# A change to a kernel

A Trainium2 kernel in raw Bass. Each change is traced through the code before it is run; then its result is given, and at the end why.

## The inputs

From the reference program:

~~~python
kernel_name = 'mk_vit_tower_cls_d1_tok_img1024_r4_5435bf'
~~~

The reference program's inputs, by name, type and shape:

~~~text
x: float32 [8, 256, 64, 2]
cls_tok: float32 [1, 1, 256]
L0_tok_log_dt: float32 [256]
L0_tok_inv_A_real: float32 [256, 64]
L0_tok_A_imag: float32 [256, 64]
L0_tok_B_ri: float32 [256, 64, 2]
L0_attn_Wq: float32 [256, 256]
L0_attn_Wk: float32 [256, 256]
L0_attn_Wv: float32 [256, 512]
L0_attn_Wg: float32 [256, 512]
L0_attn_gk_w1: float32 [256, 16]
L0_attn_gk_w2: float32 [16, 256]
L0_attn_gk_b2: float32 [256]
L0_attn_g_norm_w: float32 [128]
L0_attn_Wo: float32 [512, 256]
L0_ffn_gate_w: float32 [8, 256]
L0_ffn_w1: float32 [8, 512, 256]
L0_ffn_w2: float32 [8, 256, 512]
L0_ffn_w3: float32 [8, 512, 256]
~~~

## The kernel

This version passes the check below. Parts that the changes do not touch are left out, as marked.

~~~python
from contextlib import ExitStack
import math
import numpy as np
import concourse.bass as bass
from concourse import mybir
F32 = mybir.dt.float32
I32 = mybir.dt.int32
U32 = mybir.dt.uint32
ALU = mybir.AluOpType
ACT = mybir.ActivationFunctionType
P = 128
BATCH = 8
TOK = 256
D = 256
N_STATE = 64
HEADS = 4
DK = 64
DV = 128
# ... lines 19 to 21 left out
SUB = 32
NSUB = P // SUB
GATE_NORM = 16.0
EPS = 1e-5
E = 8
FF = 512
EW = 2 * 2 * FF + FF // P * D
TILES = BATCH * CH
REGION = BATCH * TOK + P + 8
SPARE = E * REGION
WEIGHTS = 10
XW = D + 2
ROW0 = TOK + 1
SINK = BATCH * ROW0
PAIRED = 2 * (BATCH * TOK + 1)
SLOTS = -(-((PAIRED + E * (P - 1)) // P) // 2) * 2
PAIRS = TOK // 2
LOW = 8
POW = 64
SHIFTS = D // POW
GROUP = 16
TURNS = PAIRS // GROUP
ROWS = 2 * BATCH * SHIFTS
def stage_kernel(nc, ctx, params, bri, crv, h_rows, first):
    def sb(name, shape, dt=F32):
        return ctx.enter_context(nc.sbuf_tensor(name, shape, dt))
    def sem(name):
        return ctx.enter_context(nc.semaphore(name))
    logs = sb("logs", [P, 3, PAIRS])
    b_in = sb("b_in", [P, 2, PAIRS])
    c_in = sb("c_in", [P, 2, PAIRS, BATCH])
# ... lines 53 to 60 left out
    low = sb("low", [P, 2, PAIRS, LOW])
    lt = sb("lt", [P, 2, 2, PAIRS, 4])
    wsrc = sb("wsrc", [P, SHIFTS, 2, PAIRS])
    w = sb("w", [P, 3, PAIRS, SHIFTS])
# ... lines 65 to 74 stand in the diff
    xzero = sem("xzero")
    v_step = sem("v_step")
# ... lines 77 to 93 stand in the diff
                    half = ROWS // 2
                    src = k_sb[u][par * half:(par + 1) * half]
                    dst = h_rows[bass.ds(t * 2 * GROUP + par, GROUP, step=2)] \
                        .rearrange("j c (a b) -> (c a) j b", b=POW)
                    sp.dma_start(dst, src).then_inc(k_stored[u], 16)
            with sp.Fori(0, TURNS // 2) as i:
                for u in range(2):
                    turn(2 * i + u, u)
            for u in range(2):
                sp.wait_ge(k_stored[u], 16 * TURNS)
        @block.vector
        def _(dve):
            count = [0]
            def link(ins):
# ... lines 108 to 114 stand in the diff
            link(nc.vector.tensor_scalar(ek[:], et[:], -big, -126.0, ALU.add, ALU.max))
            hi = 0.693359375
            link(nc.vector.scalar_tensor_tensor(er[:], ek[:], -hi, lg, ALU.mult, ALU.add))
            link(nc.vector.scalar_tensor_tensor(er[:], ek[:], hi - math.log(2.0), er[:], ALU.mult, ALU.add))
            link(nc.vector.tensor_scalar(et[:], ek[:], 127.0, 2.0 ** 23, ALU.add, ALU.mult))
            link(nc.vector.tensor_copy(ei[:], et[:]))
            link(nc.vector.tensor_scalar(ep[:], er[:], 1.0 / math.factorial(7), None, ALU.mult))
            for k in range(6, 0, -1):
                link(nc.vector.scalar_tensor_tensor(ep[:], ep[:], 1.0 / math.factorial(k), er[:], ALU.add, ALU.mult))
            link(nc.vector.scalar_tensor_tensor(ek[:], ep[:], 1.0, ei[:].bitcast(F32), ALU.add, ALU.mult))
# ... lines 125 to 127 left out
            link(nc.vector.tensor_scalar(tmp[:, 0], a, 1.0, None, ALU.add))
            link(nc.vector.tensor_tensor(tmp[:, 0], tmp[:, 0], tmp[:, 0], ALU.mult))
            link(nc.vector.tensor_tensor(tmp[:, 1], b, b, ALU.mult))
            link(nc.vector.tensor_tensor(tmp[:, 0], tmp[:, 0], tmp[:, 1], ALU.add))
            link(nc.vector.reciprocal(tmp[:, 0], tmp[:, 0]))
            link(nc.vector.tensor_tensor(tmp[:, 2], a, a, ALU.mult))
            link(nc.vector.tensor_tensor(tmp[:, 2], tmp[:, 2], tmp[:, 1], ALU.add))
            link(nc.vector.tensor_scalar(tmp[:, 2], tmp[:, 2], -1.0, 1.0, ALU.mult, ALU.add))
# ... lines 136 to 143 left out
            def times(out_re, out_im, p, q, zr, zi, src, op_im=ALU.add, neg=False):
                nc.vector.tensor_tensor(p, src, zr, ALU.mult).then_inc(chain, 1)
                count[0] += 1
                link(nc.vector.tensor_tensor(q, src, zi, ALU.mult))
# ... lines 148 to 153 stand in the diff
            for dst, src, k in ((1, 0, 6), (2, 0, 7), (3, 1, 7)):
                zr = zp[:, k, 0].unsqueeze(1).to_broadcast([P, 2, PAIRS])
                zi = zp[:, k, 1].unsqueeze(1).to_broadcast([P, 2, PAIRS])
                times(wsrc[:, dst, 0], wsrc[:, dst, 1], tmp[:, 0:2], tmp[:, 2:4], zr, zi, wsrc[:, src])
# ... lines 158 to 168 left out
            def turn(t, u, first):
                base = t * per_turn
                js = bass.ds(t * GROUP, GROUP)
                if not first:
                    dve.wait_ge(products_done, t - 1)
                nc.vector.tensor_copy(v[u][:, :, :, 0:LOW], low[:, :, js, :]).then_inc(v_step, 1)
                dve.wait_ge(v_step, base + 1)
                done = 1
                for k in (3, 4, 5):
                    n = 2 ** k
                    zr = zp[:, k, 0, js].unsqueeze(1).unsqueeze(3).to_broadcast([P, 2, GROUP, n])
                    zi = zp[:, k, 1, js].unsqueeze(1).unsqueeze(3).to_broadcast([P, 2, GROUP, n])
                    p, q = vt[:, 0, :, :, 0:n], vt[:, 1, :, :, 0:n]
                    nc.vector.tensor_tensor(p, v[u][:, :, :, 0:n], zr, ALU.mult).then_inc(v_step, 1)
                    nc.vector.tensor_tensor(q, v[u][:, :, :, 0:n], zi, ALU.mult).then_inc(v_step, 1)
                    done += 2
                    dve.wait_ge(v_step, base + done)
                    nc.vector.tensor_tensor(v[u][:, 0, :, n:2 * n], p[:, 0], q[:, 1], ALU.subtract).then_inc(v_step, 1)
                    last = nc.vector.tensor_tensor(v[u][:, 1, :, n:2 * n], p[:, 1], q[:, 0], ALU.add)
                    last.then_inc(v_step, 1)
# ... lines 189 to 194 stand in the diff
                for u in range(2):
# ... lines 196 to 235 stand in the diff
                for j in range(GROUP):
                    for r in range(2):
                        last = nc.tensor.matmul(k_ps[u][:, j], x[u][:, r, j], v[u][:, r, j],
                                                start=(r == 0), stop=(r == 1))
                last.then_inc(products_done, 1)
            for u in range(2):
# ... lines 242 to 254 stand in the diff
                    act.wait_ge(k_stored[u], 16 * (t - u))
                nc.scalar.copy(k_sb[u][:], k_ps[u][:]).then_inc(k_copied, 1)
            for u in range(2):
                turn(u, u, True)
# ... lines 259 to 261 left out
class Steps:
    def __init__(self, eng, sem, base=0, apart=None):
        self.eng, self.sem, self.base, self.n, self.apart = eng, sem, base, 0, apart
    def mark(self, ins):
        ins.then_inc(self.sem, 1)
        self.n += 1
    def wait(self):
        self.eng.wait_ge(self.sem, self.base + self.n)
    def wait_apart(self):
        self.wait()
        self.eng.sem_inc(self.apart, 1)
    def link(self, ins):
        self.mark(ins)
        self.wait()
class Shared:
    def __init__(self, nc, ctx):
        def sb(name, shape, dt=F32):
            return ctx.enter_context(nc.sbuf_tensor(name, shape, dt))
# ... lines 280 to 291 left out
        self.before = sb("before", [P, P])
# ... lines 293 to 295 left out
        self.pad = sb("pad", [P, XW])
# ... lines 297 to 307 left out
class ClassToken:
    def __init__(self, nc, ctx, sh, ins):
        def sb(name, shape, dt=F32):
            return ctx.enter_context(nc.sbuf_tensor("c_" + name, shape, dt))
        def sem(name):
            return ctx.enter_context(nc.semaphore("c_" + name))
        self.nc, self.sh, self.ins = nc, sh, ins
        self.cls = sb("cls", [P, 2])
        self.neg_mean, self.var, self.rstd = (sb(n, [P, 2]) for n in ("neg_mean", "var", "rstd"))
# ... lines 317 to 319 left out
        self.cols = sb("cols", [P, 2 + 2 + HEADS])
# ... lines 321 to 325 left out
        self.half = sb("half", [P, HEADS])
        self.sums, self.proj, self.vrow, self.rows = (ctx.enter_context(nc.psum_tensor("c_" + n, [P, 512], F32))
                                                      for n in ("sums", "proj", "vrow", "rows"))
        self.cls_in = sem("cls_in")
        self.made, self.pool_chain, self.act_chain = sem("made"), sem("pool_chain"), sem("act_chain")
        self.pe_did, self.act_did, self.pool_did = sem("pe_did"), sem("act_did"), sem("pool_did")
        self.weights_count = 0
    def sync(self, sp):
        sp.dma_start(self.cls[:], self.ins["cls"]).then_inc(self.cls_in, 16)
    def load_weights(self, sp):
        sh, ins = self.sh, self.ins
        wide = lambda name: ins[name].rearrange("(k p) n -> p k n", p=P)
        pairs = [(sh.wq, wide("Wq")), (sh.wk, wide("Wk")), (sh.wv, wide("Wv")), (sh.wg, wide("Wg")), (sh.wo, wide("Wo")),
                 (sh.gw1, wide("gk_w1")), (sh.gw2, ins["gk_w2"]), (sh.gb2, ins["gk_b2"]), (sh.gnorm, ins["gnorm"]),
                 (sh.gate, ins["gate"])]
# ... lines 341 to 347 stand in the diff
        nc.gpsimd.memset(self.qk[:], 0.0).then_inc(self.made, 1)
        nc.gpsimd.memset(sh.ident[:], 0.0).then_inc(self.made, 1)
        nc.gpsimd.memset(sh.causal[:], 1.0).then_inc(self.made, 1)
        nc.gpsimd.memset(sh.before[:], 1.0).then_inc(self.made, 1)
        nc.gpsimd.memset(sh.row0[:], 0.0).then_inc(self.made, 1)
# ... lines 353 to 367 stand in the diff
                                pattern=[[1, P]], channel_multiplier=-1).then_inc(self.made, 1)
        nc.gpsimd.affine_select(out=sh.before[:], in_=sh.before[:], compare_op=ALU.is_ge, fill=0.0, base=-1,
                                pattern=[[1, P]], channel_multiplier=-1).then_inc(self.made, 1)
        nc.gpsimd.affine_select(out=sh.row0[:], in_=sh.row0[:], compare_op=ALU.not_equal, fill=1.0, base=0,
# ... lines 372 to 377 left out
        nc.gpsimd.iota(sh.region[:], [[REGION, E]], base=0, channel_multiplier=0,
                       allow_small_or_imprecise_dtypes=True).then_inc(self.made, 1)
        nc.gpsimd.iota(sh.pad[:, D + 1:XW], [[0, 1]], base=SINK, channel_multiplier=1,
                       allow_small_or_imprecise_dtypes=True).then_inc(self.made, 1)
# ... lines 382 to 387 stand in the diff
        root(self.rs[:], self.dots[:, 1], 1.0 / DV, HEADS).then_inc(self.pool_chain, 1)
        pool.wait_ge(self.pool_chain, 3)
        nc.gpsimd.tensor_tensor(self.rs[:], self.rs[:], self.oc[:], ALU.mult).then_inc(self.pool_chain, 1)
        pool.wait_ge(self.pool_chain, 4)
        nc.gpsimd.tensor_tensor(self.rs[:], self.rs[:], self.gate[:], ALU.mult).then_inc(self.pool_did, 1)
        steps[0] = 4
        pool.wait_ge(self.act_did, 12)
# ... lines 395 to 401 stand in the diff
            nc.scalar.activation(self.sq2[:], self.xm[:], ACT.Square).then_inc(self.act_did, 1)
            act.wait_ge(self.pe_did, 2 + 6 * n)
            nc.scalar.activation(self.spill[:], sums(1), ACT.Copy, scale=1.0 / D, accum_out=self.var[:, n:n + 1]).then_inc(self.act_did, 1)
            act.wait_ge(self.pool_did, 2 + 3 * n)
            nc.scalar.activation(out, self.xm[:], ACT.Copy, scale=self.rstd[:, n:n + 1]).then_inc(self.act_did, 1)
# ... lines 407 to 409 left out
        act.wait_ge(self.act_did, 3)
        nc.scalar.copy(self.xb[:], self.xc[:].unsqueeze(2).to_broadcast([P, 2, P])).then_inc(self.act_did, 1)
        act.wait_ge(sh.weights_in, 16 * WEIGHTS)
        st.mark(nc.scalar.activation(sh.wo[:], sh.wo[:], ACT.Copy, scale=sh.gnorm[:]))
        act.wait_ge(self.pe_did, 3)
        st.mark(nc.scalar.mul(self.cols[:, 0:2], self.proj[:, 0:2], DK ** -0.5))
        st.link(nc.scalar.copy(self.cols[:, 2:], self.proj[:, 2:4 + HEADS]))
        act.wait_ge(self.made, 9)
        for t in range(2):
            for par in range(2):
                rows, h = slice(par * DK, (par + 1) * DK), 2 * t + par
                st.mark(nc.scalar.activation(self.qk[rows, h:h + 1], self.cols[rows, t:t + 1], ACT.Copy, scale=self.cols[rows, 2 + t:3 + t]))
        st.wait()
        nc.scalar.sem_inc(self.act_did, 1)
        nc.scalar.activation(self.gate[:], self.proj[:, 8:8 + HEADS], ACT.Silu).then_inc(self.act_did, 1)
        act.wait_ge(self.pe_did, 4)
        nc.scalar.copy(self.dots[:, 0], self.sums[:, 4:4 + HEADS]).then_inc(self.act_did, 1)
        act.wait_ge(self.pool_did, 3)
        nc.scalar.activation(self.sq4[:], self.oc[:], ACT.Square).then_inc(self.act_did, 1)
        act.wait_ge(self.pe_did, 5)
        nc.scalar.copy(self.dots[:, 1], self.sums[:, 8:8 + HEADS]).then_inc(self.act_did, 1)
        act.wait_ge(self.pe_did, 6)
        for t in range(2):
            st.mark(nc.scalar.activation(self.h2[:, t:t + 1], self.proj[:, 12 + t:13 + t], ACT.Identity, bias=self.cls[:, t:t + 1]))
        st.wait()
# ... lines 435 to 440 stand in the diff
        for k in range(2):
            st.mark(nc.scalar.copy(sh.x2c[:, k, 0:D], self.rows[0:1, D:2 * D]))
        st.mark(nc.scalar.copy(sh.sc_cls[0:1], self.proj[0:1, 16:16 + E]))
        act.wait_ge(self.pe_did, 10)
        for t in range(2):
            for par in range(2):
                rows, cols = slice(par * DK, (par + 1) * DK), slice(par * DV, (par + 1) * DV)
                st.mark(nc.scalar.activation(sh.s_cls[rows, t, cols], self.vrow[rows, (2 * t + par) * DV:(2 * t + par + 1) * DV],
                                             ACT.Copy, scale=self.cols[rows, 2 + t:3 + t]))
        st.wait()
    def tensor(self, pe):
        nc, sh = self.nc, self.sh
        def total(out, src):
            return nc.tensor.matmul(out, sh.ones[:], src, start=True, stop=True)
# ... lines 455 to 459 left out
        pe.wait_ge(self.pool_did, 1)
        pe.wait_ge(self.cls_in, 16)
        total(self.sums[:, 0:2], self.cls[:]).then_inc(self.pe_did, 1)
        pe.wait_ge(self.act_did, 1)
        total(self.sums[:, 2:4], self.sq2[:]).then_inc(self.pe_did, 1)
        pe.wait_ge(self.act_did, 3)
# ... lines 466 to 470 left out
        pe.wait_ge(self.act_did, 5)
        total(self.sums[:, 4:4 + HEADS], self.qk[:]).then_inc(self.pe_did, 1)
        pe.wait_ge(self.act_did, 8)
        total(self.sums[:, 8:8 + HEADS], self.sq4[:]).then_inc(self.pe_did, 1)
        pe.wait_ge(self.pool_did, 4)
# ... lines 476 to 480 left out
        pe.wait_ge(self.act_did, 10)
        total(self.sums[:, 12:14], self.h2[:]).then_inc(self.pe_did, 1)
        pe.wait_ge(self.act_did, 11)
        total(self.sums[:, 14:16], self.sq2[:]).then_inc(self.pe_did, 1)
        pe.wait_ge(self.act_did, 13)
        pe.wait_ge(self.made, 20)
        for n, src in enumerate((self.h2, self.x2)):
            for t in range(2):
                nc.tensor.matmul(self.rows[0:1, n * D + t * P:n * D + (t + 1) * P], src[:, t:t + 1], sh.ident[:], start=True, stop=True)
# ... lines 490 to 495 left out
def stage_attention(nc, ctx, sh, bk, h_rows, x_slots, experts, w_dram, out):
    def sb(name, shape, dt=F32):
        return ctx.enter_context(nc.sbuf_tensor("b_" + name, shape, dt))
    def sem(name):
        return ctx.enter_context(nc.semaphore(name))
    xn = sb("xn", [P, CH, D])
    xt = sb("xt", [P, 2, CH * P])
# ... lines 503 to 528 left out
    pad_row = sb("pad_row", [1, E], I32)
# ... lines 530 to 537 left out
    rstd = sb("rstd", [P, CH, 1])
# ... lines 539 to 541 left out
    half = sb("half", [P, HEADS])
# ... lines 543 to 564 left out
    q1_ready, diff_ready, exp_ready, cls_ready, counted = sem("q1_ready"), sem("diff_ready"), sem("exp_ready"), sem("cls_ready"), sem("counted")
    stored = sem("stored")
# ... lines 567 to 576 left out
    def at(b, c):
        return sh.h2[:, bass.ds(CH * b + c, 1)].rearrange("p o d -> p (o d)")
    def schedule(eng, turn):
        turn(-1, 1, True, False, False)
        turn(0, 0, True, True, False)
        with eng.Fori(0, (BATCH - 2) // 2) as i:
            turn(2 * i + 1, 1, True, True, True)
# ... lines 584 to 589 stand in the diff
            for b in range(BATCH):
                src = h_rows[:, b:b + 1, :].rearrange("(c p) o d -> p (c o) d", p=P)
                sp.dma_start(sh.h2[:, CH * b:CH * (b + 1)], src).then_inc(h_in[min(b, 2)], 16)
            sp.dma_start(x_slots[SPARE:SPARE + P], sh.pad[:]).then_inc(stored, 16)
            sp.dma_start(out[SINK:SINK + P], sh.pad[:, 0:D]).then_inc(stored, 16)
            sp.dma_start(out[0:1], sh.h2[0:1, TILES]).then_inc(stored, 16)
            assert E == BATCH
            with sp.Fori(0, BATCH) as b:
                sp.wait_ge(xn_ready, b + 1)
                sp.dma_start(experts[:, bass.ds(b, 1)], w_dram[:, bass.ds(b, 1)]).then_inc(sh.experts_in, 16)
# ... lines 600 to 609 stand in the diff
            def route(st, n, scores):
                for c in range(n):
                    st.mark(nc.vector.max(topc[:, c], scores[:, c]))
                st.wait_apart()
# ... lines 614 to 621 left out
                st.mark(nc.vector.tensor_tensor(hit[:, 0:n], oh[:, 0, 0:n], oh[:, 1, 0:n], ALU.add))
# ... lines 623 to 625 left out
            def weights(st, e, total, out0, out1):
                st.link(nc.vector.tensor_scalar(total, e, 1.0, None, ALU.add))
# ... lines 628 to 636 left out
            def turn(b, u, pre, post, tail):
                w = 1 - u
                total = 62
                st = Steps(dve, dve_step, (b + 1) * total + PRO, apart)
                if pre:
                    dve.wait_ge(h_in[2 if tail else b + 1], 16 * (BATCH - 2) if tail else 16)
# ... lines 643 to 648 left out
                    for c in range(CH):
                        st.mark(nc.vector.tensor_scalar(xn[:, c], at(b + 1, c), mom[:, c, 0:1], rstd[:, c], ALU.subtract, ALU.mult))
# ... lines 651 to 654 left out
                if tail:
                    dve.wait_ge(wo_ps, CH * b)
                    dve.sem_inc(apart, 1)
                    for c in range(CH):
                        st.mark(nc.vector.tensor_tensor(at(b - 1, c), bk[6][:, c * D:(c + 1) * D], at(b - 1, c), ALU.add))
# ... lines 660 to 663 left out
                if post:
                    for c in range(CH):
                        dve.wait_ge(tanh_sb, CH * b + c + 1)
                        st.mark(nc.vector.scalar_tensor_tensor(sg[:, c], sg[:, c], 1.0, bk[4 + c][:], ALU.add, ALU.mult))
                    st.wait()
                    nc.vector.sem_inc(sg_ready, 1)
                if tail:
# ... lines 671 to 678 left out
                    st.mark(nc.vector.tensor_copy(x2[w][:, :, :, D + 1], sh.tok[:, bass.ds(CH * (b - 1), CH)].unsqueeze(1)
                                                  .to_broadcast([P, 2, CH])))
                if post:
# ... lines 682 to 687 left out
                    for t in range(2):
                        for par in range(2):
                            rows, cols = slice(par * DK, (par + 1) * DK), slice(par * DV, (par + 1) * DV)
                            st.mark(nc.vector.scalar_tensor_tensor(
                                s1[rows, t, cols], sh.s_cls[rows, t, cols], pb[rows, CH * t, NSUB:NSUB + 1],
                                bk[2][rows, t * 2 * DV + cols.start:t * 2 * DV + cols.stop], ALU.mult, ALU.add))
                    st.wait()
                    nc.vector.sem_inc(s1_ready, 1)
                if pre:
                    dve.wait_ge(y_ps, b + 2)
                    for t in range(2):
                        st.mark(nc.vector.tensor_scalar(mn[:, t], bk[3][:, t * CH * P:(t + 1) * CH * P], sh.gb2[:, t:t + 1], None,
                                                        ALU.add))
# ... lines 701 to 709 left out
                def gate_out(c):
                    dve.wait_ge(rs_ready, CH * b + c + 1)
                    for h in range(HEADS):
                        cols = slice(h * DV, (h + 1) * DV)
                        st.mark(nc.vector.scalar_tensor_tensor(og[:, c, cols], bk[6 + c][:, cols], rs[:, c, h:h + 1],
                                                               sg[:, c, cols], ALU.mult, ALU.mult))
# ... lines 716 to 719 left out
                if pre:
# ... lines 721 to 724 left out
                    st.link(nc.vector.tensor_tensor_scan(e1[:], sh.keep[:], mn[:].rearrange("p t n -> p (t n)"), 0.0,
                                                         ALU.mult, ALU.add))
# ... lines 727 to 749 left out
                if tail:
# ... lines 751 to 753 left out
                    st.link(nc.vector.tensor_tensor(rank[:], ranks, sh.carry[:].unsqueeze(1).to_broadcast([P, CH, E]), ALU.add))
                    st.mark(nc.vector.tensor_tensor(rank[:, 1], rank[:, 1], counts[:, 0], ALU.add))
                    st.link(nc.vector.tensor_tensor(sh.carry[:], sh.carry[:], counts[:, 0], ALU.add))
                    st.link(nc.vector.tensor_tensor(sh.carry[:], sh.carry[:], counts[:, 1], ALU.add))
# ... lines 758 to 768 left out
            st = Steps(dve, dve_step, 0, apart)
# ... lines 770 to 781 left out
            st.link(nc.vector.tensor_tensor(sh.carry[:], bk[0][:, 32:32 + E], sh.region[:], ALU.add))
# ... lines 783 to 785 left out
            st = Steps(dve, dve_step, PRO + (BATCH + 2) * 62, apart)
            big = 1.5 * 2.0 ** 23
            st.link(nc.vector.tensor_copy(pad_row[:], sh.carry[0:1]))
            nc.vector.sem_inc(counted, 1)
            st.link(nc.vector.tensor_tensor(n_tiles[:], sh.carry[:], sh.region[:], ALU.subtract))
            st.link(nc.vector.tensor_scalar(n_tiles[:], n_tiles[:], 1.0 / P, (P - 1) / (2.0 * P), ALU.mult, ALU.add))
            st.link(nc.vector.tensor_scalar(n_tiles[:], n_tiles[:], big, -big, ALU.add, ALU.add))
            st.link(nc.vector.tensor_tensor_scan(ends[:], sh.ones[:, 0:E], n_tiles[:], 0.0, ALU.mult, ALU.add))
# ... lines 794 to 804 left out
            st.link(nc.vector.scalar_tensor_tensor(tab[:, 3], tab[:, 0], float(REGION), tab[:, 2], ALU.mult, ALU.add))
            st.link(nc.vector.tensor_copy(sh.tabi[:, 0], tab[:, 3]))
        @block.gpsimd
        def _(pool):
            nc.gpsimd.memset(half[:], -0.5).then_inc(kv_zero, 1)
# ... lines 810 to 814 left out
            def inverse_root(st, out, src, scale, eps, n):
                pool.sem_inc(pool_apart, 1)
                st.link(nc.gpsimd.tensor_scalar(out, src, scale, eps, ALU.mult, ALU.add))
                return nc.gpsimd.tensor_tensor(out, out, half[:, 0:n], ALU.pow)
            def root_of_rows(st, b):
                pool.wait_ge(var_ready, b + 1)
                flat = lambda t: t.rearrange("p c o -> p (c o)")
                inverse_root(st, flat(rstd[:]), flat(mom[:, :, 1:2]), 1.0, EPS, CH).then_inc(rstd_ready, 1)
            root_of_rows(Steps(pool, pool_step, 0, pool_apart), 0)
            pool.wait_ge(cls_ready, 1)
            for k in range(2):
                row = pool.value_load(cls_row[0:1, k:k + 1], min_val=0, max_val=(E - 1) * REGION)
                pool.dma_start(x_slots[bass.ds(row, 1), :], sh.x2c[:, k]).then_inc(scattered[k], 16)
            def turn(b, u, pre, post, tail):
                w = 1 - u
                total = 17
                st = Steps(pool, pool_step, (b + 1) * total + 1, pool_apart)
                flat = lambda t: t.rearrange("p c o -> p (c o)")
                if tail:
                    pool.wait_ge(var2_ready, b)
                    inverse_root(st, flat(rstd2[:]), flat(mom2[:, :, 1:2]), 1.0, EPS, CH).then_inc(rstd2_ready, 1)
                if post:
                    for c in range(CH):
                        pool.wait_ge(squared, CH * b + c + 1)
                        inverse_root(st, rs[:, c], ss[:, c], 4.0 / DV, 4.0 * EPS, HEADS).then_inc(rs_ready, 1)
                if pre:
                    pool.wait_ge(qk_used, b + 2)
                    blk = e1[:].rearrange("p (c i s) -> p c i s", i=NSUB, s=SUB)[:, :, :, SUB - 1]
                    pool.sem_inc(pool_apart, 1)
                    st.link(nc.gpsimd.tensor_copy(pb[:, :, 1:2], blk[:, :, 0:1]))
                    for i in range(1, NSUB):
                        st.link(nc.gpsimd.tensor_tensor(pb[:, :, i + 1:i + 2], pb[:, :, i:i + 1], blk[:, :, i:i + 1], ALU.mult))
                    st.mark(nc.gpsimd.tensor_tensor(
                        qs[:].rearrange("p c (i s) -> p c i s", s=SUB), qp[:].rearrange("p (c i s) -> p c i s", i=NSUB, s=SUB),
                        pb[:, :, 0:NSUB].unsqueeze(3).to_broadcast([P, 2 * CH, NSUB, SUB]), ALU.mult))
                    for i in range(2, NSUB + 1):
                        n = (i - 1) * SUB
                        if i < NSUB:
                            dec = blk[:, :, i - 1:i].to_broadcast([P, 2 * CH, n])
                            st.link(nc.gpsimd.tensor_tensor(kv_all[:, i, :, 0:n], kv_all[:, i - 1, :, 0:n], dec, ALU.mult))
                        else:
                            src = kv_all[:, i - 1].rearrange("p (t c) j -> p t c j", c=CH)[:, :, 0, 0:n]
                            dec = blk.rearrange("p (t c) i -> p t c i", c=CH)[:, :, 0, i - 1:i].to_broadcast([P, 2, n])
                            st.link(nc.gpsimd.tensor_tensor(kst[:, :, 0:n], src, dec, ALU.mult))
                    nc.gpsimd.sem_inc(kv_ready, 1)
                if pre:
                    root_of_rows(st, b + 2)
                if tail:
                    pool.wait_ge(routed, b + 1)
                    pool.sem_inc(pool_apart, 1)
                    for c in range(CH):
                        for k in range(2):
                            nc.gpsimd.indirect_dma_start(
                                x_slots, bass.IndirectOffsetOnAxis(ap=posi[w][:, k, c:c + 1], axis=0), x2[w][:, k, c], None) \
                                .then_inc(scattered[w], 16)
                if total - st.n:
                    nc.gpsimd.sem_inc(pool_step, total - st.n)
                assert st.n <= total, st.n
            schedule(pool, turn)
            pool.wait_ge(scattered[0], 16 * 4 * (BATCH // 2) + 16)
            pool.wait_ge(scattered[1], 16 * 4 * (BATCH // 2) + 16)
        @block.scalar
        def _(act):
            def turn(b, u, pre, post, tail):
                total = 11
                st = Steps(act, act_step, (b + 1) * total)
                if pre:
                    act.wait_ge(xt_ps, b + 2)
                    nc.scalar.copy(xt[:], bk[0][:].rearrange("p (k n) -> p k n", k=2)).then_inc(xt_sb, 1)
# ... lines 884 to 900 left out
                if pre:
                    act.wait_ge(mn_ready, b + 2)
                    st.link(nc.scalar.activation(ay[:], mn[:], ACT.Abs))
                    st.link(nc.scalar.activation(ay[:], ay[:], ACT.Exp, scale=-1.0))
# ... lines 905 to 908 left out
                if pre:
                    act.wait_ge(cums_ready, b + 2)
                    nc.scalar.activation(e2[:], e2[:], ACT.Exp, scale=-1.0 / GATE_NORM)
                    nc.scalar.activation(e3[:], e3[:], ACT.Exp, scale=1.0 / GATE_NORM)
                    nc.scalar.activation(e1[:], e1[:], ACT.Exp, scale=1.0 / GATE_NORM).then_inc(exps_ready, 1)
# ... lines 914 to 924 left out
                if pre:
                    act.wait_ge(qk_used, b + 2)
                    for par in range(2):
                        rows = slice(par * DK, (par + 1) * DK)
                        nc.scalar.copy(q1[rows, par].rearrange("p c j -> p (c j)"), qp[rows]).then_inc(q1_ready, 1)
                    for c in range(CH):
                        act.wait_ge(g_ps, CH * (b + 1) + c + 1)
                        nc.scalar.activation(sg[:, c], bk[4 + c][:], ACT.Tanh, scale=0.5).then_inc(tanh_sb, 1)
                if total - st.n:
                    nc.scalar.sem_inc(act_step, total - st.n)
                assert st.n <= total, st.n
# ... lines 936 to 941 stand in the diff
                for k in range(2):
                    last = nc.tensor.matmul(out, lhs(k), rhs(k), start=(k == 0), stop=(k == 1))
                return last
            pe.wait_ge(hit_ready, 1)
            nc.tensor.matmul(bk[0][:, 32:32 + E], sh.ones[:], hit[:, 0], start=True, stop=True).then_inc(rank_ps, 1)
            def turn(b, u, pre, post, tail):
# ... lines 948 to 961 left out
                if pre:
                    pe.wait_ge(xt_sb, b + 2)
                    project(bk[0][0:RANK, 0:CH * P], lambda k: sh.gw1[:, k], lambda k: xt[:, k]).then_inc(t16_ps, 1)
                if post:
# ... lines 966 to 968 left out
                    for c in range(CH):
                        heads = bk[6 + c][:].rearrange("p (h i) -> p h i", i=P)
                        for t in range(2):
                            for i in range(NSUB):
                                cols = slice(i * SUB, (i + 1) * SUB)
                                last = nc.tensor.matmul(heads[:, 2 * t:2 * t + 2, cols], kv_all[:, i, CH * t + c],
                                                        q1[:, :, CH * t + c, cols], start=True, stop=True)
# ... lines 976 to 989 left out
                def outputs(c):
                    pe.wait_ge(masked, CH * b + c + 1)
                    for t in range(2):
                        nc.tensor.matmul(bk[6 + c][:, t * 2 * DV:(t + 1) * 2 * DV], qs[:, CH * t + c],
                                         (sh.s_cls if c == 0 else s1)[:, t], start=True, stop=False)
                        for h in (2 * t, 2 * t + 1):
                            cols = slice(h * DV, (h + 1) * DV)
                            last = nc.tensor.matmul(bk[6 + c][:, cols], am[:, c, h], v[:, c, cols], start=False, stop=(h % 2 == 1))
# ... lines 998 to 1016 left out
                if pre:
                    for out, wt, done in ((bk[2], sh.wk, k_ps), (bk[1], sh.wq, q_ps)):
                        for t in range(2):
                            last = project(out[:, t * CH * P:(t + 1) * CH * P], lambda k: wt[:, k, t * P:(t + 1) * P],
                                           lambda k: xt[:, k])
# ... lines 1022 to 1024 left out
                    for c in range(CH):
                        project(bk[4 + c][:], lambda k: xt[:, k, c * P:(c + 1) * P], lambda k: sh.wv[:, k]).then_inc(v_ps, 1)
# ... lines 1027 to 1041 left out
                def g_rows(c):
                    pe.wait_ge(v_sb, CH * (b + 1) + c + 1)
                    project(bk[4 + c][:], lambda k: xt[:, k, c * P:(c + 1) * P], lambda k: sh.wg[:, k]).then_inc(g_ps, 1)
# ... lines 1045 to 1062 left out
def stage_experts(nc, ctx, sh, bk, experts, x_slots, out):
    def sb(name, shape, dt=F32):
        return ctx.enter_context(nc.sbuf_tensor(name, shape, dt))
    def sem(name):
        return ctx.enter_context(nc.semaphore(name))
# ... lines 1068 to 1071 left out
    xt = [sb(f"ext{u}", [P, 2, P]) for u in range(2)]
# ... lines 1073 to 1082 left out
    def schedule(eng, turn):
        for u in range(2):
            turn(u, u, 4)
        with eng.Fori(1, SLOTS // 2 - 2) as i:
# ... lines 1087 to 1090 left out
    with nc.Block() as block:
        @block.sync
        def _(sp):
            sp.wait_ge(added, 16 * SLOTS)
            sp.dma_start(out[ROW0:SINK].rearrange("(b r) d -> b r d", r=ROW0)[:, 0],
                         out[0:1].to_broadcast([BATCH - 1, D])).then_inc(out_stored, 16)
            sp.wait_ge(out_stored, 16)
        @block.gpsimd
        def _(pool):
            def take(s, u):
                pool.wait_ge(x_in[u], 8 * (s - u) + 16)
                pool.sem_inc(apart, 1)
                nc.gpsimd.tensor_copy(meta[:, bass.ds(s, 1)].rearrange("p o k -> p (o k)"), xs[u][:, D:XW]).then_inc(meta_taken, 1)
            take(0, 0)
            take(1, 1)
            def turn(s, u, left):
                if left >= 2:
                    take(s + 2, u)
                if not (isinstance(s, int) and s < 1):
                    pool.wait_ge(added, 16 * s)
                pool.wait_ge(meta_taken, s + 1)
                pool.sem_inc(apart, 1)
                nc.gpsimd.tensor_copy(wt[u][:], meta[:, bass.ds(s, 1), 0:1].rearrange("p o k -> p (o k)")).then_inc(meta_ready, 1)
                nc.gpsimd.tensor_copy(out_row[u][:], meta[:, bass.ds(s, 1), 1:2].rearrange("p o k -> p (o k)")).then_inc(meta_ready, 1)
                pool.wait_ge(meta_ready, 2 * s + 2)
                pool.wait_ge(y_sb, s + 1)
                pool.sem_inc(apart, 1)
                nc.gpsimd.indirect_dma_start(out, bass.IndirectOffsetOnAxis(ap=out_row[u][:], axis=0), ys[u][:], None,
                                             compute_op=ALU.add).then_inc(added, 16)
# ... lines 1120 to 1126 left out
            def turn(s, u, left):
                dve.wait_ge(ht_ps, s + 1)
                nc.vector.tensor_copy(ht[u][:], bh[:].rearrange("p (j n) -> p j n", n=P)).then_inc(ht_sb, 1)
                if left >= 1:
                    gate(s + 1, 1 - u)
            schedule(dve, turn)
        @block.scalar
        def _(act):
            def load(s, u):
                row = act.value_load(sh.tabi[0:1, 0, bass.ds(s, 1)], min_val=0, max_val=SPARE)
                act.dma_start(xs[u][:], x_slots[bass.ds(row, P), :]).then_inc(x_in[u], 16)
            def x_copy(s, u, more):
                act.wait_ge(xt_ps, s + 1)
                nc.scalar.copy(xt[u][:], bt[:, 0:2 * P].rearrange("p (k n) -> p k n", k=2)).then_inc(xt_sb, 1)
# ... lines 1141 to 1151 left out
            def turn(s, u, left):
                if left >= 2:
                    x_copy(s + 2, u, left >= 4)
                if left >= 1:
                    silu(s + 1, 1 - u)
                act.wait_ge(y_ps, s + 1)
                act.wait_ge(meta_ready, 2 * s + 2)
                act.sem_inc(apart, 1)
                nc.scalar.activation(ys[u][:], by[u][:, 0:D], ACT.Copy, scale=wt[u][:]).then_inc(y_sb, 1)
            schedule(act, turn)
        @block.tensor
        def _(pe):
# ... lines 1164 to 1171 left out
            def expert_of(s):
                return pe.value_load(sh.tabi[0:1, 1, bass.ds(s, 1)], min_val=0, max_val=E - 1)
            def up(s, u):
                e = expert_of(s)
                pe.wait_ge(xt_sb, s + 1)
                for m, bank in enumerate((ba[u], bb[u])):
                    for k in range(2):
                        col = (2 * m + k) * FF
                        last = nc.tensor.matmul(bank[:], xt[u][:, k], experts[:, bass.ds(e, 1), col:col + FF]
# ... lines 1181 to 1185 left out
            def turn(s, u, left):
                if left >= 2:
                    x_transpose(s + 2, u)
                pe.wait_ge(h_ready, s + 1)
                for j in range(FF // P):
                    last = nc.tensor.transpose(bh[:, j * P:(j + 1) * P], hh[u][:, j * P:(j + 1) * P], sh.ident[:])
                last.then_inc(ht_ps, 1)
                if left >= 1:
                    up(s + 1, 1 - u)
                e = expert_of(s)
                pe.wait_ge(ht_sb, s + 1)
                if not (isinstance(s, int) and s < 2):
                    pe.wait_ge(y_sb, s - 1)
                for j in range(FF // P):
                    col = 4 * FF + j * D
                    last = nc.tensor.matmul(by[u][:, 0:D], ht[u][:, j], experts[:, bass.ds(e, 1), col:col + D]
                                            .rearrange("p o n -> p (o n)"), start=(j == 0), stop=(j == FF // P - 1))
                last.then_inc(y_ps, 1)
            schedule(pe, turn)
def build(nc, ins, out):
    h_rows = nc.dram_tensor("h_rows", (TOK, BATCH, D), F32, kind="Internal").ap()
    x_slots = nc.dram_tensor("x_slots", (SPARE + P, XW), F32, kind="Internal").ap()
    with ExitStack() as ctx:
        sh = Shared(nc, ctx)
# ... lines 1210 to 1213 left out
        with ExitStack() as stage:
            stage_attention(nc, stage, sh, bk, h_rows, x_slots, experts, ins["experts"], out)
        with ExitStack() as stage:
            stage_experts(nc, stage, sh, bk, experts, x_slots, out)
def kernel(**inputs):
# ... lines 1219 to 1223 left out
    par = lambda a: a.reshape(PAIRS, 2, N_STATE).transpose(1, 2, 0).reshape(P, PAIRS)
    log_dt = _np.repeat(g["L0_tok_log_dt"][:, None], N_STATE, axis=1)
    split = lambda w: w.transpose(2, 0, 1).reshape(w.shape[2] // P, P, E, w.shape[1]).transpose(1, 2, 0, 3).reshape(P, E, -1)
    a = {
        "params": _np.stack([par(log_dt), par(g["L0_tok_inv_A_real"]), par(g["L0_tok_A_imag"])], axis=1),
        "b": _np.stack([par(g["L0_tok_B_ri"][..., r]) for r in range(2)], axis=1),
        "c": g["x"].reshape(BATCH, PAIRS, 2, N_STATE, 2).transpose(2, 3, 4, 1, 0).reshape(P, 2, PAIRS, BATCH),
# ... lines 1231 to 1247 left out
    return r.results[0]["out"][:SINK].reshape(BATCH, ROW0, D)
~~~

## The check

Each version is built for the chip and then run in the instruction-level simulator with its race detector on. The run must end, and the outputs must be finite and agree with the reference within bounds. A version can fail by a data race, a semaphore race, a deadlock, NaN or inf, wrong values, a read of memory that it has not written, or a refusal by the build. The simulator fills memory that was never written with NaN and refuses most reads of bytes that still belong to an earlier tile.

## Change 1, to the kernel above

~~~diff
--- before.py
+++ after.py
@@ -65,10 +65,10 @@
     v = [sb(f"v{u}", [P, 2, GROUP, POW]) for u in range(2)]
     vt = sb("vt", [P, 2, 2, GROUP, POW // 2])
     x = [sb(f"x{u}", [P, 2, GROUP, ROWS]) for u in range(2)]
-    xt = sb("xt", [P, 2, 2, GROUP, BATCH, SHIFTS])
+    xt = [sb(f"xt{u}", [P, 2, 2, GROUP, BATCH, SHIFTS]) for u in range(2)]
     k_sb = [sb(f"k_sb{u}", [ROWS, GROUP, POW]) for u in range(2)]
     k_ps = [ctx.enter_context(nc.psum_tensor(f"k_ps{u}", [ROWS, GROUP, POW], F32)) for u in range(2)]
-    params_in = sem("params_in")
+    params_in, b_arrived, c_arrived = sem("params_in"), sem("b_arrived"), sem("c_arrived")
     chain = sem("a_chain")
     powers_ready = sem("powers_ready")
     w_ready = sem("w_ready")
@@ -77,17 +77,22 @@
     v_ready = sem("v_ready")
     x_step = sem("x_step")
     x_ready = sem("x_ready")
+    xt_ready, x_half = sem("xt_ready"), sem("x_half")
     products_done = sem("products_done")
     k_copied = sem("k_copied")
     k_stored = [sem(f"k_stored{u}") for u in range(2)]
+    def x_sum(u, par):
+        ps, cols = slice(par * N_STATE, (par + 1) * N_STATE), slice(par * ROWS // 2, (par + 1) * ROWS // 2)
+        return (x[u][ps, :, :, cols], xt[u][ps, 0].rearrange("p r j c a -> p r j (c a)"),
+                xt[u][ps, 1].rearrange("p r j c a -> p r j (c a)"))
     with nc.Block() as block:
         @block.sync
         def _(sp):
             first.sync(sp)
             sp.dma_start(logs[:], params).then_inc(params_in, 16)
-            sp.dma_start(b_in[:], bri).then_inc(params_in, 16)
-            sp.dma_start(c_in[:], crv).then_inc(params_in, 16)
             first.load_weights(sp)
+            sp.dma_start(b_in[:], bri).then_inc(b_arrived, 16)
+            sp.dma_start(c_in[:], crv).then_inc(c_arrived, 16)
             def turn(t, u):
                 sp.wait_ge(k_copied, t + 1)
                 for par in range(2):
@@ -108,7 +113,7 @@
                 count[0] += 1
                 ins.then_inc(chain, 1)
                 dve.wait_ge(chain, count[0])
-            dve.wait_ge(params_in, 48)
+            dve.wait_ge(params_in, 16)
             big = 1.5 * 2.0 ** 23
             lg = logs[:, 0:2]
             link(nc.vector.tensor_scalar(et[:], lg, 1.0 / math.log(2.0), big, ALU.mult, ALU.add))
@@ -148,6 +153,7 @@
                 nc.vector.tensor_tensor(out_re, p[:, 0], q[:, 1], ALU.subtract).then_inc(chain, 1)
                 count[0] += 1
                 link(nc.vector.tensor_tensor(out_im, p[:, 1], q[:, 0], ALU.add))
+            dve.wait_ge(b_arrived, 16)
             link(nc.vector.tensor_scalar(tmp[:, 0:2], b_in[:], 2.0, None, ALU.mult))
             cur = tmp[:, 0:2]
             link(nc.vector.tensor_copy(wsrc[:, 0], cur))
@@ -189,6 +195,9 @@
                     done += 2
                     dve.wait_ge(v_step, base + done)
                 nc.vector.sem_inc(v_ready, 1)
+                if u == 1:
+                    dve.wait_ge(xt_ready, t + 1)
+                    nc.vector.tensor_tensor(*x_sum(u, 1), ALU.add).then_inc(x_half, 1)
             for u in range(2):
                 turn(u, u, True)
             with dve.Fori(1, TURNS // 2) as i:
@@ -196,40 +205,42 @@
                     turn(2 * i + u, u, False)
         @block.gpsimd
         def _(pool):
-            first.pool(pool)
+            first.pool_constants(pool)
             for u in range(2):
                 nc.gpsimd.memset(x[u][:], 0.0).then_inc(xzero, 1)
+            first.pool(pool)
             pool.wait_ge(xzero, 2)
+            pool.wait_ge(c_arrived, 16)
             pool.wait_ge(w_ready, 3)
-            def turn(t, u, first):
+            def turn(t, u, first, i=0):
                 js = bass.ds(t * GROUP, GROUP)
                 shape = [P, GROUP, BATCH, SHIFTS]
+                if u == 1 and not first:
+                    pool.wait_ge(x_half, i)
                 for half in range(2):
                     for r in range(2):
                         cc = c_in[:, half, js].unsqueeze(3).to_broadcast(shape)
                         ww = w[:, half + r, js].unsqueeze(2).to_broadcast(shape)
-                        nc.gpsimd.tensor_tensor(xt[:, half, r], cc, ww, ALU.mult).then_inc(x_step, 1)
-                pool.wait_ge(x_step, 6 * t + 4)
+                        nc.gpsimd.tensor_tensor(xt[u][:, half, r], cc, ww, ALU.mult).then_inc(x_step, 1)
+                pool.wait_ge(x_step, 4 * (t + 1))
+                nc.gpsimd.sem_inc(xt_ready, 1)
                 if not first:
                     pool.wait_ge(products_done, t - 1)
-                for par in range(2):
-                    ps = slice(par * N_STATE, (par + 1) * N_STATE)
-                    cols = slice(par * ROWS // 2, (par + 1) * ROWS // 2)
-                    nc.gpsimd.tensor_tensor(x[u][ps, :, :, cols], xt[ps, 0].rearrange("p r j c a -> p r j (c a)"),
-                                            xt[ps, 1].rearrange("p r j c a -> p r j (c a)"), ALU.add) \
-                        .then_inc(x_step, 1)
-                pool.wait_ge(x_step, 6 * t + 6)
-                nc.gpsimd.sem_inc(x_ready, 1)
+                for par in range(2 - u):
+                    nc.gpsimd.tensor_tensor(*x_sum(u, par), ALU.add).then_inc(x_ready, 1)
+                pool.wait_ge(x_ready, 3 * i + 2 + u)
             for u in range(2):
                 turn(u, u, True)
             with pool.Fori(1, TURNS // 2) as i:
                 for u in range(2):
-                    turn(2 * i + u, u, False)
+                    turn(2 * i + u, u, False, i)
         @block.tensor
         def _(pe):
             first.tensor(pe)
-            def turn(t, u, first):
-                pe.wait_ge(x_ready, t + 1)
+            def turn(t, u, first, i=0):
+                pe.wait_ge(x_ready, 3 * i + 2 + u)
+                if u == 1:
+                    pe.wait_ge(x_half, i + 1)
                 pe.wait_ge(v_ready, t + 1)
                 if not first:
                     pe.wait_ge(k_copied, t - 1)
@@ -242,13 +253,14 @@
                 turn(u, u, True)
             with pe.Fori(1, TURNS // 2) as i:
                 for u in range(2):
-                    turn(2 * i + u, u, False)
+                    turn(2 * i + u, u, False, i)
         @block.scalar
         def _(act):
             first.scalar(act)
             act.wait_ge(powers_ready, 1)
             for r, (part, sign) in enumerate(((0, 1.0), (1, -1.0), (0, -1.0))):
                 nc.scalar.mul(w[:, r], wsrc[:, :, part].rearrange("p a j -> p j a"), sign).then_inc(w_ready, 1)
+            first.scalar_rows(act)
             def turn(t, u, first):
                 act.wait_ge(products_done, t + 1)
                 if not first:
@@ -341,7 +353,7 @@
         for dst, src in pairs:
             sp.dma_start(dst[:], src).then_inc(sh.weights_in, 16)
         assert len(pairs) == WEIGHTS
-    def pool(self, pool):
+    def pool_constants(self, pool):
         nc, sh = self.nc, self.sh
         nc.gpsimd.memset(sh.ones[:], 1.0).then_inc(self.pool_did, 1)
         nc.gpsimd.memset(self.half[:], -0.5).then_inc(self.made, 1)
@@ -353,15 +365,7 @@
         nc.gpsimd.memset(sh.s_cls[:], 0.0).then_inc(self.made, 1)
         nc.gpsimd.memset(sh.sc_cls[:], 0.0).then_inc(self.made, 1)
         nc.gpsimd.memset(sh.x2c[:, :, D + 1:XW], 0.0).then_inc(self.made, 1)
-        def root(out, src, scale, n):
-            nc.gpsimd.tensor_scalar(out, src, scale, EPS, ALU.mult, ALU.add).then_inc(self.pool_chain, 1)
-            steps[0] += 1
-            pool.wait_ge(self.pool_chain, steps[0])
-            return nc.gpsimd.tensor_tensor(out, out, self.half[:, 0:n], ALU.pow)
-        steps = [0]
         pool.wait_ge(self.made, 9)
-        pool.wait_ge(self.act_did, 2)
-        root(self.rstd[:, 0:1], self.var[:, 0:1], 1.0, 1).then_inc(self.pool_did, 1)
         nc.gpsimd.affine_select(out=sh.ident[:], in_=sh.ident[:], compare_op=ALU.not_equal, fill=1.0, base=0,
                                 pattern=[[-1, P]], channel_multiplier=1).then_inc(self.made, 1)
         nc.gpsimd.affine_select(out=sh.causal[:], in_=sh.causal[:], compare_op=ALU.is_ge, fill=0.0, base=0,
@@ -382,6 +386,16 @@
         nc.gpsimd.iota(sh.tok[:], [[ROW0, BATCH], [P, CH]], base=1, channel_multiplier=1,
                        allow_small_or_imprecise_dtypes=True).then_inc(self.made, 1)
         nc.gpsimd.memset(sh.pad[:, 0:D + 1], 0.0).then_inc(self.made, 1)
+    def pool(self, pool):
+        nc, sh = self.nc, self.sh
+        steps = [0]
+        def root(out, src, scale, n):
+            nc.gpsimd.tensor_scalar(out, src, scale, EPS, ALU.mult, ALU.add).then_inc(self.pool_chain, 1)
+            steps[0] += 1
+            pool.wait_ge(self.pool_chain, steps[0])
+            return nc.gpsimd.tensor_tensor(out, out, self.half[:, 0:n], ALU.pow)
+        pool.wait_ge(self.act_did, 2)
+        root(self.rstd[:, 0:1], self.var[:, 0:1], 1.0, 1).then_inc(self.pool_did, 1)
         pool.wait_ge(self.act_did, 7)
         nc.gpsimd.tensor_tensor(self.oc[:], self.cols[:, 4:], self.dots[:, 0], ALU.mult).then_inc(self.pool_did, 1)
         pool.wait_ge(self.act_did, 9)
@@ -395,7 +409,7 @@
         root(self.rstd[:, 1:2], self.var[:, 1:2], 1.0, 1).then_inc(self.pool_did, 1)
     def scalar(self, act):
         nc, sh = self.nc, self.sh
-        st = Steps(act, self.act_chain)
+        st = self.steps = Steps(act, self.act_chain)
         def norm(n, src, sums, out):
             st.link(nc.scalar.activation(self.spill[:], sums(0), ACT.Copy, scale=-1.0 / D, accum_out=self.neg_mean[:, n:n + 1]))
             st.link(nc.scalar.activation(self.xm[:], src, ACT.Identity, bias=self.neg_mean[:, n:n + 1]))
@@ -435,6 +449,9 @@
         nc.scalar.sem_inc(self.act_did, 1)
         act.wait_ge(self.pe_did, 7)
         norm(1, self.h2[:], lambda k: self.sums[:, 12 + 2 * k:14 + 2 * k], self.x2[:])
+    def scalar_rows(self, act):
+        nc, sh = self.nc, self.sh
+        st = self.steps
         act.wait_ge(self.pe_did, 9)
         act.wait_ge(self.made, 20)
         st.mark(nc.scalar.copy(sh.h2[0:1, TILES], self.rows[0:1, 0:D]))
@@ -584,6 +601,11 @@
             turn(2 * i + 2, 0, True, True, True)
         turn(BATCH - 1, 1, False, True, True)
         turn(BATCH, 0, False, False, True)
+    def pad_rows(eng, n):
+        eng.wait_ge(counted, 1)
+        for e in range(n, E, 2):
+            row = eng.value_load(pad_row[0:1, e:e + 1], min_val=0, max_val=SPARE)
+            eng.dma_start(x_slots[bass.ds(row, P), :], sh.pad[:]).then_inc(stored, 16)
     with nc.Block() as block:
         @block.sync
         def _(sp):
@@ -600,10 +622,7 @@
                 sp.wait_ge(res_used, b + 1)
                 sp.dma_start(out[bass.ds(b * ROW0 + 1, TOK), :].rearrange("(c p) d -> p c d", p=P),
                              sh.h2[:, bass.ds(CH * b, CH)]).then_inc(stored, 16)
-            sp.wait_ge(counted, 1)
-            for e in range(E):
-                row = sp.value_load(pad_row[0:1, e:e + 1], min_val=0, max_val=SPARE)
-                sp.dma_start(x_slots[bass.ds(row, P), :], sh.pad[:]).then_inc(stored, 16)
+            pad_rows(sp, 0)
             sp.wait_ge(stored, 16 * (3 + BATCH + E))
         @block.vector
         def _(dve):
@@ -936,6 +955,7 @@
             act.wait_ge(diff_ready, 1)
             nc.scalar.activation(tw[:, 0:1, 0], tw[:, 0:1, 0], ACT.Exp).then_inc(exp_ready, 1)
             schedule(act, turn)
+            pad_rows(act, 1)
         @block.tensor
         def _(pe):
             def project(out, lhs, rhs):
~~~

### Trace

1. Hunks in diff order.
   - `xt` becomes two buffers. `params_in` is split into `params_in`, `b_arrived`, `c_arrived`. `xt_ready` and `x_half` are new, and `x_sum` is a new helper.
   - SP: the `b_in` and `c_in` loads move behind the weight loads.
   - DVE: the first wait becomes `params_in` 16, a `b_arrived` wait is added, and turns with u=1 take one half-sum of `x[1]`.
   - Pool: constants and `x` memsets precede `first.pool`. The loop uses `xt[u]`, new `x_step` and `x_ready` counts, and `x_half`.
   - PE: new `x_ready` and `x_half` waits.
   - ACT: `scalar_rows` runs after the `w` copies.
   - ClassToken: `pool` and `scalar` are each split.
   - Attention: the pad-row DMAs are shared by SP and ACT.

2. Inputs. Is anything read before it arrives? `logs` is the only `params_in` transfer, so 16 is its full count. DVE reads `b_in` in `tensor_scalar(tmp[:, 0:2], b_in[:], ...)`, directly after `dve.wait_ge(b_arrived, 16)`. Pool reads `c_in` inside `turn`, after `c_arrived` 16. Each semaphore has one DMA, so no partial completion of another can fill its count. The left-out DVE lines 125-127 and 136-143 are not visible; the printed neighbours work on `a`, `b` and `tmp`.

3. Sizes. ROWS = 2*8*4 = 64, TURNS = 128/16 = 8, and the Fori gives i = 1, 2, 3 with turns 2 to 7. One `xt` is 2*2*16*8*4*4 = 8192 bytes per partition. The printed buffers of the stage, with both `xt`, sum to 102,912 bytes. The left-out buffers and the place of the `experts` allocation prevent a full total. PSUM is unchanged: two `k_ps` of 4096 bytes (two banks each) plus four class banks make eight.

4. `x_step`: four increments a turn. Turn 0 waits 4, turn 1 waits 8, turn 2 waits 12, turn 7 waits 32. The old two sum increments have left this semaphore, so the counts agree. `xt_ready` then rises to t+1, after the products have completed.

5. `x_ready`: `range(2 - u)` gives two increments for u=0 and one for u=1. Turn 0: wait 2. Turn 1: 3. Turn 2 (i=1): 5. Turn 3: 6. Turn 6 (i=3): 11. Turn 7: 12. Pool's and PE's formulas are both `3 * i + 2 + u`. Can increments from a later turn fill an earlier wait? Pool itself waits for the full count before the next turn, so no.

6. `x_half`: DVE adds one at turns 1, 3, 5 and 7. PE waits i+1: turn 1 waits 1, turn 3 waits 2, turn 7 waits 4. Pool waits i before refilling `xt[1]`: turn 3 waits 1, which is DVE's read in turn 1; turn 7 waits 3, the read in turn 5. Thus the refill follows DVE's read. Pool's own reads of `xt[0]` and `xt[1]` completed under `x_ready` in the same turn.

7. Who may still read `x[1]` when DVE writes it? For t=3 the DVE turn began with `dve.wait_ge(products_done, t - 1)`, that is 2, so PE's turns 0 and 1 are complete. For t=1 nobody has read it. The memset of `x[1]` is before Pool's `xzero` 2 wait, which precedes Pool's `xt_ready` increments; DVE waits 2 at t=1. DVE's previous write is ordered through PE's `x_half` wait and `products_done`. Pool's half is partitions 0-63, columns 0-32; DVE's is 64-127, columns 32-64, so they are disjoint.

8. Is the DVE operand form legal? Output and inputs are [64, 2, 16, 32]; the `(c a)` group is contiguous. Both inputs start at partition 64, the same quadrant, so the hang with inputs of different quadrants described in the Trainium skill's "VectorE: DVE Perf Modes" does not arise. `*x_sum(u, 1)` yields out, in0, in1 in that order.

9. Cycle among the turns? DVE turn 1 waits for Pool turn 1's products, which need `w_ready` 3, which needs `powers_ready`, signalled before DVE's turns since ACT needs it. `v_ready` is raised before DVE waits for `xt_ready`. Pool turn 3 needs `x_half` 1, then `products_done` 2. PE turn 1 needs `x_half` 1, `v_ready` 2, `x_ready` 3, all from turns 0 and 1. DVE turn 3 needs PE turn 1. Everything points backwards, so no cycle forms.

10. Class-token split on Pool. `made` increments keep their order among themselves, and `made` 9 is still waited before the affine selects and before any use of `self.half`. `pool_chain` runs: root 1, root of `rs` 2, then 3, 4, `steps[0] = 4`, last root 5. `pool_did` starts with `ones` as before, then `rstd`. Could ACT need something before `act_did` 2 which Pool now delays? ACT and PE need `pool_did` 1 there, issued first in `pool_constants`. The constants' printed lines wait only for `made`.

11. `scalar_rows`. ACT's `act_did` reaches: 3 for norm 0, 4 `xb`, 5 `qk`, 6 gate, 7, 8, 9, 10 `h2`, 13 after norm 1. PE waits 13 at most in the printed lines, and the moved part only marks `act_chain`. PE's rows and `vrow` products come in `first.tensor`, before its turns, so ACT's `pe_did` 9 and 10 are reachable. Lines 490-495 are left out. `self.steps` is the same object, so `n` carries on across the split. The `w` copies touch `w` and `wsrc` only.

12. Does the later reading of class banks collide with kernel matmuls? `rows`, `proj` and `vrow` are tensors separate from `k_ps`, and ACT's `k_ps` copies come later on its own queue. `sh.h2[0:1, TILES]`, `x2c` and `s_cls` have their printed consumers in the next stage, after this Block. PE's turns wait for `k_copied` only from t=2, and ACT's delay merely stalls them.

13. Pad rows. SP takes e = 0, 2, 4, 6 and ACT 1, 3, 5, 7, eight in all. Both wait `counted` 1, raised after the linked copy to `pad_row`. Does the shared `stored` semaphore permit a false pass? The printed wait is 16*(3+8+8) = 304: pads and class row 3, batches 8, pads 8. It equals every increment, so it is met only when all have landed, whichever queue finishes first. This matters because the Trainium skill's "DMA: Bandwidth & Descriptors" says intermediate counts do not identify finished data.

14. Do pad destinations overlap? REGION is 2048+128+8 = 2184; a 128-row pad beginning after an expert's filled rows remains in its region, and the two queues take different experts. The `SPARE` rows lie past all regions. ACT issues plain HWDGE copies, also used by `act.dma_start` in the experts stage. ACT arrives after its schedule; DVE's `counted` does not depend on anything ACT does afterwards. SP's total wait holds the Block open for ACT's DMAs.

15. Weighing. No printed line yields a fault. The riskiest new access is DVE's write of the upper half of `x[1]` and its read of `xt[1]`. It is closed by `dve.wait_ge(xt_ready, t + 1)`, the turn's `products_done` wait, and Pool's `pool.wait_ge(x_half, i)`. The remaining doubt is the unseen allocation total and unseen class lines. The forecast is that the version passes.

Verdict before the run: it passes the check (chance of passing: 87 in 100).

### Result

The version passed the check.

## Why change 1 passed

A near version failed with a data race:

~~~text
RaceCondition: Serialization hazard (Pool instruction with Q7 core 0 reading SBUF partitions 64-79 then Pool instruction with Q7 core 4 reading SBUF partitions 64-79): the earlier instruction is Pool instruction #43 and engine Pool is only synchronized with Pool instructions through #41 when the current instruction issues; two Q7 cores both reading, or both writing, the same 16 SBUF partitions at the same time can corrupt data and hang the Pool engine (seen on trn2 hardware). Make the Pool engine wait for the earlier instruction's completion before it issues the current one.
Earlier instruction:
[cut]
~~~

From that version to this one:

~~~diff
--- before.py
+++ after.py
@@ -213,9 +213,9 @@
             pool.wait_ge(c_arrived, 16)
             pool.wait_ge(w_ready, 3)
-            def turn(t, u, first, i_turn=None):
+            def turn(t, u, first, i=0):
                 js = bass.ds(t * GROUP, GROUP)
                 shape = [P, GROUP, BATCH, SHIFTS]
                 if u == 1 and not first:
-                    pool.wait_ge(x_half, i_turn)
+                    pool.wait_ge(x_half, i)
                 for half in range(2):
                     for r in range(2):
@@ -229,4 +229,5 @@
                 for par in range(2 - u):
                     nc.gpsimd.tensor_tensor(*x_sum(u, par), ALU.add).then_inc(x_ready, 1)
+                pool.wait_ge(x_ready, 3 * i + 2 + u)
             for u in range(2):
                 turn(u, u, True)
~~~

The easiest place to break was Pool's hand-over from one turn to the next. In a turn with `u` 0, `for par in range(2 - u)` ends with a sum on partitions 64-127. Its Q7 cores count from partition 64, so core 0 reads 64-79. The next turn's products span all 128 partitions, so core 4 reads 64-79.

`pool.wait_ge(x_ready, 3 * i + 2 + u)` keeps the two apart. It demands 2 after turn 0, 5 after turn 2 and 11 after turn 6, which is every sum Pool has issued so far. The old code had `pool.wait_ge(x_step, 6 * t + 6)` there.

The near version lacked this Pool wait, and its message names core 0 and then core 4 reading partitions 64-79. Pool was synchronized only through #41 and the earlier instruction was #43. Likely #43 is the `par` 1 sum and the later instruction a product of the following turn. The x_half wait is skipped in turn 1, and elsewhere it covers only DVE's read.

The deciding rule, that two cores must not both read the same 16 partitions at once, comes from the message, which reports it as seen on trn2 hardware. The Trainium skill's "GPSIMD Engine Reference" adds that consecutive Pool instructions are no barrier between cores. The passing version on a chip: not run.

The trace in hindsight. Steps 5 and 6 came nearest. Step 5 counted the deciding wait correctly (2, 3, 5, 6, 11, 12), and step 6 used it only for the reuse of `xt`. No step asked which Q7 core reads which partitions, and step 15 named DVE's access to `x[1]` and `xt[1]` as the riskiest, so the hazard that the near version met was not among those that the trace examined.

Step 9 placed the `powers_ready` increment, which is left out, by inference. Step 3's allocation total, step 10's constants and step 11's class lines also rested partly on left-out lines. The pass settles the open doubts of space and class-token order for the build and simulator.

To carry over. When a Pool completion wait is removed or moved and one Pool instruction starts at partition 64 while the next starts at 0, map the Q7 cores of each from its start partition. Then name the wait that completes the first before the second issues.
